# A change to a kernel

A Trainium2 kernel in raw Bass. Each change is traced through the code before it is run; then its result is given, and at the end why.

## The inputs

From the reference program:

~~~python
kernel_name = 'mk_xattn_ffn_d1_seqx_r8_9e6e47'
~~~

The reference program's inputs, by name, type and shape:

~~~text
x: float32 [16, 128, 256]
fside_S2_0: float32 [128]
ctx_2048: float32 [16, 128, 256]
L0_xattn_k: float32 [16, 256]
L0_ffn_Wg: float32 [16, 256]
L0_ffn_W1: float32 [16, 176, 256]
L0_ffn_W3: float32 [16, 176, 256]
L0_ffn_W2: float32 [16, 256, 176]
L0_ffn_Ws1: float32 [352, 256]
L0_ffn_Ws3: float32 [352, 256]
L0_ffn_Ws2: float32 [256, 352]
~~~

## The kernel

This version passes the check below. Parts that the changes do not touch are left out, as marked.

~~~python
from contextlib import ExitStack
import numpy as np
import concourse.bass as bass
from concourse import mybir
ALU = mybir.AluOpType
ACT = mybir.ActivationFunctionType
AX_X = mybir.AxisListType.X
F32 = mybir.dt.float32
BF16 = mybir.dt.bfloat16
I32 = mybir.dt.int32
U32 = mybir.dt.uint32
P = 128
# ... lines 13 to 15 left out
UNITS = B * D // P
# ... lines 17 to 23 left out
HI = INTER // 2
# ... lines 25 to 27 left out
TILES = TOK * TOPK // P + E // 2
# ... lines 29 to 40 left out
DEPTH = 4
LIVE = TILES
LATE = 8
# ... lines 44 to 49 left out
def build(nc, x_d, ctx_d, ctxt_d, ctxr_d, toep_d, bias_d, wg_d, experts_d, ws13_d, ws2_d, out_d):
    rows_d = nc.dram_tensor("rows_scratch", ((E + 1) * REGION, ROW), F32, kind="Internal").ap()
    y_d = nc.dram_tensor("y_scratch", (TOPK * TOK + 2 * E * P, L), F32, kind="Internal").ap()
    with ExitStack() as ctx:
        def sb(name, shape, dt=F32):
            return ctx.enter_context(nc.sbuf_tensor(name, shape, dt))
        def sem(name):
            return ctx.enter_context(nc.semaphore(name))
        heads_ps = [ctx.enter_context(nc.psum_tensor(f"heads{i}", [P, 1024], F32)) for i in range(2)]
        bank = [heads_ps[i // 2][:, i % 2 * 512:(i % 2 + 1) * 512] for i in range(4)]
        bank += [ctx.enter_context(nc.psum_tensor(f"bank{i}", [P, 512], F32)) for i in range(4, 8)]
# ... lines 61 to 87 left out
        before = sb("before", [P, P], BF16)
# ... lines 89 to 101 left out
        tile_e = sb("tile_e", [1, TILES], I32)
# ... lines 103 to 125 left out
        hid_tr = [carve(2 * P)[0:HI, :].rearrange("p (b n) -> p b n", b=2) for _ in range(2)]
# ... lines 127 to 148 left out
        g_ps = bank[5][:, 0:L]
        tr_ps = bank[6][:, 0:L].rearrange("p (b n) -> p b n", b=LB)
        xn_ps = bank[7][:, 0:L].rearrange("p (b n) -> p b n", b=LB)
        logit_ps = bank[7][:, 256:256 + E]
        map_ps = [bank[7][0:1, at:at + TILES] for at in range(0, 5 * TILES, TILES)]
        rank_ps = [bank[i][:, at:at + NE].rearrange("p (t e) -> p t e", e=E) for i, at in
                   ((5, 256), (5, 256), (6, 0), (6, NE))]
        count_ps = bank[6][:, 256:256 + UNITS * E].rearrange("p (t e) -> p t e", e=E)
        up_ps = [bank[i][:, 0:2 * INTER] for i in (0, 1)]
        ht_ps = [bank[i][0:HI, 0:2 * P].rearrange("p (b n) -> p b n", b=2) for i in (2, 3)]
        dn_ps = [bank[i][:, 0:L] for i in (4, 5)]
        xt_ps = [bank[i][:, 0:L].rearrange("p (b n) -> p b n", b=LB) for i in (6, 7)]
        wait_taken = sem("wait_taken")
        toep_in = [sem(f"toep_in{n}") for n in range(4)]
        bias_in, wg_in, wsh_in, w_in = sem("bias_in"), sem("wg_in"), sem("wsh_in"), sem("w_in")
        x_in = [sem(f"x_in{n}") for n in range(5)]
        ctr_in, cn_in, cr_in = ([sem(f"{n}{q}") for q in range(2)] for n in ("ctx_tr_in", "ctx_n_in", "ctx_rep_in"))
        const = sem("const")
        skipw_ready, sums_ready = sem("skipw_ready"), sem("sums_ready")
        m1, q1, e1, p1, b1 = sem("mean1"), sem("square1"), sem("vareps1"), sem("rstd1"), sem("shift1")
        v_ready, vc_ready, vt_ps = sem("v_ready"), sem("vc_ready"), sem("vt_ps")
        kv_ready, kv_even = sem("kv_ready"), sem("kv_even")
        conv_done, prod_ready, even_done, sum_done = sem("conv_done"), sem("prod_ready"), sem("even_done"), sem("sum_done")
        g_done, skip_ready, xa_ready, resid_ready = sem("g_done"), sem("skip_ready"), sem("xa_ready"), sem("resid_ready")
        m2, q2, e2, p2, b2 = sem("mean2"), sem("square2"), sem("vareps2"), sem("rstd2"), sem("shift2")
        row_ready, xt_done, xnt_all = sem("row_ready"), sem("xt_done"), sem("xnt_all")
        logits_done, logits_ready = sem("logits_done"), sem("logits_ready")
        r = sem("route_step")
        counted, pad_ready, owners_ready, map_done = sem("counted"), sem("pad_ready"), sem("owners_ready"), sem("map_done")
        mx_sub, exp_done, sel_ready, rank_done, slots_ready, map_ready, placed = (
            sem("mx_sub"), sem("exp_done"), sem("sel_ready"), sem("rank_done"), sem("slots_ready"), sem("map_ready"), sem("placed"))
        scattered, padded = sem("scattered"), sem("padded")
        s_up, s_silu, s_hid, s_down = sem("shared_up"), sem("shared_silu"), sem("shared_hid"), sem("shared_down")
        rows_in = [sem(f"rows_in{b}") for b in range(DEPTH)]
# ... lines 183 to 188 stand in the diff
        sends_ready, unit_ps, unit_ready = sem("sends_ready"), sem("unit_ps"), sem("unit_ready")
        ten_in = sem("ten_in")
        back_in, last_in = sem("back_in"), [sem(f"last_in{i}") for i in range(4)]
        other_in = [sem(f"other_in{g}") for g in range(MIXED)]
        others_in = [sem(f"others_in{b}") for b in range(DEPTH)]
        added, finished = sem("added"), sem("finished")
        out_sent = sem("out_sent")
        block = ctx.enter_context(nc.Block())
        def v_forward(q):
            part = v[:, q, :]
            return bass.AP(part.tensor, part.offset + P - 1, [list(part.ap[0]), [P, LB], [-1, P]])
        def at_least(eng, s, n):
            if isinstance(n, int) and n <= 0:
                return
            eng.wait_ge(s, n)
        def part(eng):
            eng.sem_inc(wait_taken, 1)
        def routed(eng, step, until):
            for t in range(2 * DEPTH):
                step(t, t % DEPTH, t // DEPTH)
            for t in range(2 * DEPTH, until):
                step(t, t % DEPTH, t // DEPTH)
            static = LIVE - LATE - DEPTH
            with eng.Fori(until // DEPTH, static // DEPTH) as it:
                for b in range(DEPTH):
# ... lines 214 to 219 stand in the diff
            return rows[:, UNITS - LIVE + t, :] if is_late(t) else xg[b]
        def rows_landed(eng, t, b, before):
            if is_late(t):
                eng.wait_ge(late_in[t - LIVE + LATE], 16)
            else:
                eng.wait_ge(rows_in[b], before * 16 + 16)
        def is_mixed(t):
            return isinstance(t, int) and MIXED0 <= t < MIXED0 + MIXED
        C_IDENT, C_SUM, C_BLOCKS, C_ALL = 4, 5, 8, 21
        @block.sync
        def _(sp):
            def load_x(lo, hi, landed):
                sp.dma_start(resid[:, lo:hi, :], x_d[lo:hi].rearrange("u p l -> p u l")).then_inc(landed, 16)
            def load_tr(u):
                if u >= 2:
                    sp.wait_ge(kv_ready, u - 1)
                sp.dma_start(ctx_tr[:, u % 2, :, :].rearrange("p b n -> p (b n)"), ctxt_d[u]).then_inc(ctr_in[u % 2], 16)
            def load_n(u):
                if u >= 2:
                    sp.wait_ge(skip_ready, u - 1)
                    sp.wait_ge(vc_ready, u - 1)
                sp.dma_start(ctx_n[:, u % 2, :], ctx_d[u]).then_inc(cn_in[u % 2], 16)
            def load_rep(u):
                if u >= 2:
                    sp.wait_ge(prod_ready, (u - 1) * 2)
                sp.dma_start(ctx_rep[:, u % 2, :, :].rearrange("p h l -> p (h l)"), ctxr_d[u]).then_inc(cr_in[u % 2], 16)
            def load_expert(e, landed):
                sp.dma_start(experts[:, bass.ds(e, 1), :], experts_d[:, bass.ds(e, 1), :]).then_inc(landed, 16)
            def load_toep(q):
                for part in range(2):
                    h = q * HH + part * HH // 2
                    sp.dma_start(toep[:, h:h + HH // 2, :], toep_d[:, h:h + HH // 2, :]).then_inc(toep_in[2 * q + part], 16)
            load_x(0, 2, x_in[0])
            sp.dma_start(bias_c[:], bias_d).then_inc(bias_in, 16)
# ... lines 254 to 263 left out
            for u in range(2, UNITS):
# ... lines 265 to 269 left out
                elif u == 12:
                    sp.dma_start(ws13[:], ws13_d).then_inc(wsh_in, 16)
                elif u == 13:
# ... lines 273 to 278 left out
            for e in range(E):
                at = sp.value_load(pad_at[0:1, e:e + 1], min_val=0, max_val=E * REGION)
                sp.dma_start(rows_d[bass.ds(at, P)], pad_row[:, 0, :]).then_inc(padded, 16)
            sp.wait_ge(map_ready, 1)
            sp.wait_ge(padded, 16 * (E + 1))
            def gather(t, b, before):
                if not (isinstance(t, int) and t < DEPTH):
                    sp.wait_ge(xtr_ps, t - (DEPTH - 1))
                    sp.wait_ge(taken, t - (DEPTH - 1))
                at = sp.value_load(tile_row[0:1, bass.ds(t, 1)], min_val=0, max_val=E * REGION)
                if isinstance(t, int) and t in (0, DEPTH):
                    need = sp.value_load(tile_need[0:1, t // DEPTH:t // DEPTH + 1], min_val=16 * TOPK * PACED, max_val=16 * TOPK * UNITS)
                    sp.wait_ge(scattered, need)
                if is_mixed(t):
                    sp.dma_start(xg[b][0:HALF], rows_d[bass.ds(at, HALF)]).then_inc(rows_in[b], 16)
                    also = sp.value_load(other_row[0:1, t - MIXED0:t - MIXED0 + 1], min_val=0, max_val=E * REGION + HALF)
                    sp.dma_start(xg[b][HALF:P], rows_d[bass.ds(also, HALF)]).then_inc(others_in[b], 16)
                else:
                    sp.dma_start(xg[b], rows_d[bass.ds(at, P)]).then_inc(rows_in[b], 16)
            def load_other(g):
                if g < 4:
                    sp.wait_ge(s_up, GROUPS * len(CHUNKS))
                elif g < 7:
                    sp.wait_ge(s_down, UNITS)
                e = sp.value_load(other_e[0:1, g:g + 1], min_val=0, max_val=E - 1)
                sp.dma_start(other_mem[g], experts_d[:, bass.ds(e, 1), :].rearrange("p a n -> p (a n)")).then_inc(other_in[g], 16)
            y_v = y_d[0:TOPK * TOK].rearrange("(u p k) l -> p u (k l)", k=TOPK, p=P)
            def sends_of(i, b):
                return sp.value_load(tile_row[0:1, bass.ds(i * DEPTH + (TILES + b), 1)],
                                     min_val=16, max_val=16 * (LIVE // DEPTH))
            def read_back(i, u0, units, into, signal, sends=None):
# ... lines 310 to 313 left out
                sp.dma_start(into.rearrange("p k u l -> p u (k l)"), y_v[:, bass.ds(u0, units), :]).then_inc(signal, 16)
            def send_out(u0, units):
                sp.dma_start(out_d[bass.ds(u0, units)].rearrange("u p l -> p u l"), resid[:, bass.ds(u0, units), :]
                             ).then_inc(out_sent, 16)
            def store(i, u0, units):
                sp.wait_ge(finished, i + 1)
                send_out(u0, units)
# ... lines 321 to 323 left out
            def late_gather(j):
                t = LIVE - LATE + j
                at = sp.value_load(tile_row[0:1, t:t + 1], min_val=0, max_val=E * REGION)
                sp.dma_start(rows[:, UNITS - LATE + j, :], rows_d[bass.ds(at, P)]).then_inc(late_in[j], 16)
            others_at = {5: (0,), 7: (1,), 8: (2,), 9: (3,), 10: (4,), 11: (5,), 13: (6,), 14: (7,)}
            late_at = {25: 0, 27: 1, 29: 2, 31: 3}
            for m in range(4):
                for j in range(8):
                    t = m * 8 + j
                    gathers(m, j, j + 1)
                    if t == 2 * DEPTH - 1:
                        sp.wait_ge(scattered, 16 * TOPK * UNITS)
                    for g in others_at.get(t, ()):
                        load_other(g)
                    if t in late_at:
                        late_gather(late_at[t])
            for b in range(DEPTH):
                gathers(4, b, b + 1)
            sp.wait_ge(sends_ready, 1)
            read_back(0, 0, 2, back, back_in)
            for b in range(DEPTH):
                gathers(4, DEPTH + b, DEPTH + b + 1)
                late_gather(DEPTH + b)
            def round_of(m):
                sends = []
                for b in range(DEPTH):
                    gathers(m, b, b + 1)
                    sends.append(sends_of(m - 4, b))
                store(m - 5, m * 2 - 10, 2)
                read_back(m - 4, m * 2 - 8, 2, back, back_in, sends)
                gathers(m, DEPTH, 2 * DEPTH)
            with sp.Fori(5, 8) as m:
                round_of(m)
            sends = [sends_of(4, b) for b in range(DEPTH)]
            store(3, 6, 2)
            read_back(4, 8, 2, back, back_in, sends)
            read_back(5, 10, 2, back_ten, ten_in)
# ... lines 361 to 367 stand in the diff
                    sp.wait_ge(unit_ready, i // 2 + 1)
                    send_out(12 + i, 1)
                else:
                    store(6 + i // 2, 12 + i, 1)
            sp.wait_ge(out_sent, 16 * 10)
            for b in range(DEPTH):
                sp.wait_ge(y_sent[b], 16 * ((LIVE - 1 - b) // DEPTH + 1))
        @block.scalar
        def _(act):
            def moments(x, ln, u, m, sq, e):
                nc.scalar.activation(spread[:], x, ACT.Identity, scale=-1.0 / L, accum_out=ln[:, u, 0:1]).then_inc(m, 1)
                act.wait_ge(m, u + 1)
                nc.scalar.activation(spread[:], x, ACT.Square, bias=ln[:, u, 0:1], accum_out=ln[:, u, 1:2]
                                     ).then_inc(sq, 1)
                act.wait_ge(sq, u + 1)
                nc.scalar.activation(ln[:, u, 2:3], ln[:, u, 1:2], ACT.Identity, scale=1.0 / L, bias=eps[:]
                                     ).then_inc(e, 1)
            def moments1(u):
                act.wait_ge(x_in[0 if u < 2 else 1 if u < 4 else u // 4 + 1], 16)
                moments(resid[:, u, :], ln1, u, m1, q1, e1)
            def moments2(u):
                act.wait_ge(resid_ready, u + 1)
                moments(resid[:, u, :], ln2, u, m2, q2, e2)
            def shift1(u):
                act.wait_ge(p1, u + 1)
                nc.scalar.activation(ln1[:, u, 4:5], ln1[:, u, 0:1], ACT.Identity, scale=ln1[:, u, 3:4]).then_inc(b1, 1)
            def shift2(u):
                act.wait_ge(p2, u + 1)
                nc.scalar.activation(ln2[:, u, 4:5], ln2[:, u, 0:1], ACT.Identity, scale=ln2[:, u, 3:4]).then_inc(b2, 1)
            def norm1(u):
                act.wait_ge(b1, u + 1)
                if u >= 2:
                    act.wait_ge(vt_ps, u - 1)
                    act.wait_ge(vc_ready, u - 1)
# ... lines 402 to 439 left out
            def src_tr(w, p):
                if not (isinstance(w, int) and w < 2):
# ... lines 442 to 444 left out
            def silu(w, p):
                act.wait_ge(up_done, w + 1)
                if not (isinstance(w, int) and w < 2):
                    act.wait_ge(hid_ready, w - 1)
                nc.scalar.activation(act1[p], up_ps[p][:, 0:INTER], ACT.Silu).then_inc(silu_done, 1)
            def store_y(t, p, b, before):
                act.wait_ge(dn_done, t + 1)
                at_least(act, y_sent[b], before * 16)
                nc.scalar.activation(y_sb[b], dn_ps[p], ACT.Copy).then_inc(y_ready, 1)
            def silu_shared(s):
                rows_c = CHUNKS[s % len(CHUNKS)][1]
                act.wait_ge(s_up, s + 1)
                if s >= 2:
                    act.wait_ge(s_hid, s - 1)
                nc.scalar.activation(act_s[s % 2][0:rows_c, :], bank[2 * (s % 2)][0:rows_c, :], ACT.Silu
                                     ).then_inc(s_silu, 1)
            act.wait_ge(sum_done, UNITS)
            shift2(UNITS - 2)
            norm2(UNITS - 2)
            copy_logits(UNITS - 3)
            moments2(UNITS - 1)
            silu_shared(0)
            shift2(UNITS - 1)
            norm2(UNITS - 1)
            copy_xn(UNITS - 2)
            silu_shared(1)
            copy_logits(UNITS - 2)
            copy_xn(UNITS - 1)
            silu_shared(2)
            copy_logits(UNITS - 1)
            exponentials(BATCHES - 1)
            nc.scalar.preload_act_table(ACT.Silu)
            for s in range(3, GROUPS * len(CHUNKS)):
                silu_shared(s)
            src_tr(0, 0)
            def routed_step(t, b, before):
                p = b % 2
# ... lines 482 to 488 stand in the diff
            for i in range(2):
                act.wait_ge(unit_ps, i + 1)
                nc.scalar.activation(resid[:, 12 + 2 * i, :], unit_sum[i], ACT.Copy).then_inc(unit_ready, 1)
        @block.gpsimd
        def _(pool):
            n = [0]
            def done(ins):
                n[0] += 1
                ins.then_inc(const, 1)
                pool.wait_ge(const, n[0])
            done(nc.gpsimd.memset(neg_half[:], -0.5))
            done(nc.gpsimd.memset(eps[:], EPS))
            done(nc.gpsimd.memset(ident[:], 0.0))
            done(nc.gpsimd.affine_select(out=ident[:], in_=ident[:], compare_op=ALU.not_equal, fill=1.0, base=0,
                                         pattern=[[-1, P]], channel_multiplier=1))
            done(nc.gpsimd.memset(sum_i[:], 0.0))
            done(nc.gpsimd.memset(blocks[:], 1.0))
            bv = blocks[:].rearrange("p (n j) -> p n j", j=C)
            done(nc.gpsimd.affine_select(out=bv, in_=bv, compare_op=ALU.is_ge, fill=0.0, base=0,
                                         pattern=[[-C, P // C], [0, C]], channel_multiplier=1))
            done(nc.gpsimd.affine_select(out=bv, in_=bv, compare_op=ALU.is_ge, fill=0.0, base=C - 1,
                                         pattern=[[C, P // C], [0, C]], channel_multiplier=-1))
            def rstd1(u):
                pool.wait_ge(e1, u + 1)
                nc.gpsimd.tensor_tensor(ln1[:, u, 3:4], ln1[:, u, 2:3], neg_half[:], ALU.pow).then_inc(p1, 1)
            def rstd2(u):
                pool.wait_ge(e2, u + 1)
                nc.gpsimd.tensor_tensor(ln2[:, u, 3:4], ln2[:, u, 2:3], neg_half[:], ALU.pow).then_inc(p2, 1)
            def v_ctx(u):
                pool.wait_ge(v_ready, u + 1)
                if u >= 2:
                    pool.wait_ge(g_done, u - 1)
                pool.wait_ge(cn_in[u % 2], 16 * (u // 2 + 1))
# ... lines 522 to 529 left out
            def scatter(u, choices):
# ... lines 531 to 533 left out
                for k in choices:
                    pool.indirect_dma_start(
                        rows_d, bass.IndirectOffsetOnAxis(ap=slot_i[:, u, k:k + 1].bitcast(U32), axis=0),
                        rows[:, u, :], None).then_inc(scattered, 16)
            def routing_constants():
                done(nc.gpsimd.memset(ones[:], 1.0))
                done(nc.gpsimd.affine_select(out=before[:], in_=ones[:], compare_op=ALU.is_gt, fill=0.0, base=0,
# ... lines 541 to 580 left out
            def send(t, b):
# ... lines 582 to 584 left out
                pool.indirect_dma_start(
                    y_d, bass.IndirectOffsetOnAxis(ap=dest_i[b][:, 0:1].bitcast(U32), axis=0),
                    y_sb[b], None,
                    bounds_check=TOPK * TOK - 1, oob_is_err=False).then_inc(y_sent[b], 16)
            with pool.Fori(0, LIVE // DEPTH) as it:
# ... lines 590 to 592 left out
        def _(dve):
# ... lines 594 to 603 left out
            def kv_half(par):
# ... lines 605 to 607 left out
                for blk in range(LB):
                    for m in range(2):
                        last = nc.vector.tensor_tensor(
                            kv[:, 0, blk, :].rearrange("p (h m i j) -> p h m i j", m=2, i=C, j=C)[:, par::2, m],
                            tr_ps[:, blk, :].rearrange("p (h m i) -> p h m i", m=2, i=C)[:, par::2, m].unsqueeze(3)
                            .to_broadcast([P, HH // 2, C, C]),
                            ctx_tr[:, 0, blk, :].rearrange("p (h m j) -> p h m j", m=2, j=C)[:, par::2, m].unsqueeze(2)
# ... lines 615 to 847 left out
            def tile_map():
# ... lines 849 to 852 left out
                nc.vector.tensor_copy(tile_e[:], map_ps[0])
# ... lines 854 to 861 left out
                    if b >= 1:
                        places(b - 1)
                    less_max(b)
                if b >= 0 and stage == 1:
                    scores(b)
                if b >= 0 and stage == 2:
                    keep_groups(b)
                    choose(b)
                if b >= 0 and stage == 3:
                    choices(b)
                    marks(b)
                product(u, 0)
                if u >= 1:
                    add_x(u - 1)
                if b >= 0 and stage == 3:
                    dve.wait_ge(g_done, u + 1)
                    slot_of_expert(b)
                if u + 1 < UNITS:
                    kv_blocks(u + 1)
                skip_term(u)
                if b >= 0 and stage == 1:
                    groups(b)
                if b >= 0 and stage == 3:
                    slots(b)
                product(u, 1)
            def hidden(t, p, b):
                dve.wait_ge(silu_done, t + 1)
                if not (isinstance(t, int) and t < 2):
                    dve.wait_ge(ht_done, t - 1)
                dve.wait_ge(taken, t + 1)
                nc.vector.scalar_tensor_tensor(hid[p], act1[p], picked[:, b, 0:1], up_ps[p][:, INTER:],
                                               ALU.mult, ALU.mult).then_inc(hid_ready, 1)
            def copy_h(w, p):
                dve.wait_ge(ht_done, w + 1)
# ... lines 896 to 901 stand in the diff
                dve.wait_ge(s_silu, s + 1)
                if g >= 2:
                    dve.wait_ge(s_down, GT * (g - 1))
                nc.vector.tensor_tensor(hid_s[g % 2][0:rows_c, c, :], act_s[s % 2][0:rows_c, :],
                                        bank[2 * (s % 2) + 1][0:rows_c, :], ALU.mult).then_inc(s_hid, 1)
            def add_z(u):
                dve.wait_ge(s_down, u + 1)
                nc.vector.tensor_tensor(resid[:, u, :], dn_ps[u % 2], resid[:, u, :], ALU.add).then_inc(z_added, 1)
            def take(t, b, before):
                src = rows_of(t, b)
                rows_landed(dve, t, b, before)
                if not (isinstance(t, int) and t < DEPTH):
                    dve.wait_ge(dest_ready, t + (1 - DEPTH))
                e = dve.value_load(tile_e[0:1, bass.ds(t, 1)], min_val=0, max_val=E - 1)
                gates = src[:, L:].rearrange("p (i e) -> p i e", e=E)
                if is_mixed(t):
                    dve.wait_ge(others_in[b], (t - MIXED0) // DEPTH * 16 + 16)
                    nc.vector.tensor_copy(picked[0:HALF, b, :].unsqueeze(2), gates[0:HALF, :, bass.ds(e, 1)])
                    e = dve.value_load(other_e[0:1, t - MIXED0:t - MIXED0 + 1], min_val=0, max_val=E - 1)
                    nc.vector.tensor_copy(picked[HALF:P, b, :].unsqueeze(2), gates[HALF:P, :, bass.ds(e, 1)]).then_inc(taken, 1)
                else:
                    nc.vector.tensor_copy(picked[:, b, :].unsqueeze(2), gates[:, :, bass.ds(e, 1)]).then_inc(taken, 1)
            def place(t, b, before):
                at_least(dve, y_sent[b], before * 16)
                nc.vector.tensor_copy(dest_i[b][:, 0:1], picked[:, b, 1:2]).then_inc(dest_ready, 1)
            add_x(UNITS - 1)
            hidden_shared(0)
            keep_groups(2)
            choose(2)
            choices(2)
            marks(2)
            hidden_shared(1)
            places(2)
            hidden_shared(2)
# ... lines 936 to 945 left out
            choose(3)
            choices(3)
            marks(3)
            add_z(2)
            add_z(3)
            hidden_shared(5)
            places(3)
            dve.wait_ge(counted, 1)
            slot_of_expert(3)
            slots(3)
            rows_per_expert()
            hidden_shared(6)
            add_z(4)
            add_z(5)
            tile_starts()
            hidden_shared(7)
            add_z(6)
            add_z(7)
            tile_places()
            mixed_places()
            hidden_shared(8)
            tile_owners()
            hidden_shared(9)
            add_z(8)
            add_z(9)
            tile_lists_of()
            tile_ends()
            hidden_shared(10)
            tile_map()
            hidden_shared(11)
            add_z(10)
            add_z(11)
            last_places()
            add_z(12)
# ... lines 980 to 990 stand in the diff
                    nc.vector.tensor_tensor(mem[:, 0], mem[:, 0], mem[:, 1], ALU.add).then_inc(added, 1)
                if step == 1:
                    nc.vector.tensor_tensor(mem[:, 2], mem[:, 2], mem[:, 3], ALU.add).then_inc(added, 1)
                if step == 2:
                    dve.wait_ge(added, i * 3 + 2)
                    nc.vector.tensor_tensor(mem[:, 0], mem[:, 0], mem[:, 2], ALU.add).then_inc(added, 1)
                if step == 3:
                    dve.wait_ge(added, i * 3 + 3)
                    nc.vector.tensor_tensor(to, to, mem[:, 0], ALU.add).then_inc(finished, 1)
            def add_pair(i, u0, step):
                if step == 0:
                    dve.wait_ge(back_in, i * 16 + 16)
                add_part(i, resid[:, bass.ds(u0, 2), :], back, step)
            def add_ten():
                dve.wait_ge(ten_in, 16)
                for step in range(TOPK):
                    add_part(5, resid[:, 10:12, :], back_ten, step)
            def add_last(i):
                dve.wait_ge(last_in[i], 16)
                for step in range(TOPK):
                    add_part(6 + i // 2, resid[:, 12 + i:13 + i, :], back_last[i], step)
            def steps(m, lo, hi, pair=None, u0=None):
                for j in range(lo, hi):
                    routed_step(m * 8 + j, j % DEPTH, m * 2 + j // DEPTH)
                    if isinstance(m, int) and m == 0 and j in (2, 4):
                        (last_needs if j == 2 else last_counts)()
                    if pair is not None and 3 <= j <= 6:
                        add_pair(pair, u0, j - 3)
            for m in range(4):
                steps(m, 0, 8)
# ... lines 1021 to 1027 stand in the diff
        @block.tensor
        def _(pe):
            def transpose_v(u):
                pe.wait_ge(v_ready, u + 1)
                if u >= 1:
                    pe.wait_ge(kv_ready, u)
                for blk in range(LB):
                    last = nc.tensor.transpose(tr_ps[:, blk, :], v[:, u % 2, blk * P:(blk + 1) * P], ident[:])
                last.then_inc(vt_ps, 1)
            def convolve(u, par):
                q = u % 2
                if par == 0:
                    if u < 2:
                        pe.wait_ge(toep_in[2 * q], 16)
                        pe.wait_ge(toep_in[2 * q + 1], 16)
                    if u == 0:
                        pe.wait_ge(kv_even, 1)
                    else:
                        pe.wait_ge(kv_ready, u + 1)
                elif u == 0:
                    pe.wait_ge(kv_ready, 1)
                if u >= 1:
                    pe.wait_ge(prod_ready, 2 * u - 1 + par)
                for i in range(HH // 2):
                    h = par + 2 * i
                    nc.tensor.matmul(y_ps[par][:, i, :], kv[:, q, 0, h * P:(h + 1) * P], toep[:, q * HH + h, :],
                                     start=True, stop=False)
                    last = nc.tensor.matmul(y_ps[par][:, i, P:], kv[:, q, 1, h * P:(h + 1) * P],
                                            toep[:, q * HH + h, 0:P], start=False, stop=True)
                last.then_inc(conv_done, 1)
            def sums(u, par):
                if u == 0:
                    pe.wait_ge(sums_ready, 2)
                pe.wait_ge(prod_ready, 2 * u + 1 + par)
# ... lines 1062 to 1074 left out
            def transpose_xn(u):
# ... lines 1076 to 1079 left out
                for blk in range(LB):
                    last = nc.tensor.transpose(xn_ps[:, blk, :], rows[:, u, blk * P:(blk + 1) * P], ident[:])
                last.then_inc(xt_done, 1)
            def router(u):
# ... lines 1084 to 1086 left out
                for blk in range(LB):
                    last = nc.tensor.matmul(logit_ps, xn_tr_all[:, u, blk, :], wg[:, blk, :],
                                            start=blk == 0, stop=blk == LB - 1)
                last.then_inc(logits_done, 1)
            def ranks(b):
# ... lines 1092 to 1096 left out
                    pe.wait_ge(kv_ready, UNITS)
                nc.tensor.matmul(rank_ps[b], before[:], sel_bf[:, lo:hi, :], start=True, stop=False)
                for t in range(hi - 1):
                    to = max(t + 1, lo)
                    last = nc.tensor.matmul(rank_ps[b][:, to - lo:, :], ones[:],
                                            sel_bf[:, t:t + 1, :].to_broadcast([P, hi - to, E]),
                                            start=False, stop=t == hi - 2)
                last.then_inc(rank_done, 1)
            pe.wait_ge(const, C_IDENT)
            for _ in range(WARM_UP):
                nc.tensor.transpose(y_ps[1][:, 0, 0:P], ident[:], ident[:])
            transpose_v(0)
            for _ in range(WARM_ON):
                nc.tensor.transpose(y_ps[1][:, 0, 0:P], ident[:], ident[:])
            for u in range(UNITS):
                convolve(u, 0)
                if u >= 1:
                    sums(u - 1, 0)
                    sums(u - 1, 1)
                if u >= ROUTE0 and (u - ROUTE0) % TB == 3:
                    ranks((u - ROUTE0) // TB)
                skip_sum(u)
                if u + 1 < UNITS:
                    transpose_v(u + 1)
                if u >= 2:
                    transpose_xn(u - 2)
                convolve(u, 1)
                if u >= 2:
                    router(u - 2)
            expert_of = [pe.alloc_register(f"expert_of{b}") for b in range(DEPTH)]
            def up_w(e, blk):
                at = blk * 2 * INTER
                return experts[:, bass.ds(e, 1), at:at + 2 * INTER].rearrange("p a n -> p (a n)")
            def down_w(e, c):
# ... lines 1131 to 1137 stand in the diff
                pe.wait_ge(xtr_ready, t + 1)
                if is_mixed(t):
# ... lines 1140 to 1146 stand in the diff
                                         start=blk == 0, stop=blk == LB - 1)
                        last = nc.tensor.matmul(up_ps[p][HALF:P], x_tr[p][:, blk, HALF:P], other_w13[g][:, blk, :],
                                                start=blk == 0, stop=blk == LB - 1)
# ... lines 1150 to 1156 stand in the diff
                                            start=blk == 0, stop=blk == LB - 1)
                last.then_inc(up_done, 1)
            def turn_h(w, p):
                pe.wait_ge(hid_ready, w + 1)
                if not (isinstance(w, int) and w < 2):
                    pe.wait_ge(htr_ready, w - 1)
                for c in range(2):
                    last = nc.tensor.transpose(ht_ps[p][:, c, :], hid[p][:, c * HI:(c + 1) * HI], ident[:])
                last.then_inc(ht_done, 1)
            def turn_x(t, p, b, before):
                src = rows_of(t, b)
                rows_landed(pe, t, b, before)
                if is_mixed(t):
                    pe.wait_ge(others_in[b], (t - MIXED0) // DEPTH * 16 + 16)
                if not (isinstance(t, int) and t < 2):
                    pe.wait_ge(xtr_ready, t - 1)
                for blk in range(LB):
                    last = nc.tensor.transpose(xt_ps[p][:, blk, :], src[:, blk * P:(blk + 1) * P], ident[:])
                last.then_inc(xtr_ps, 1)
            def tile_lists():
                pe.wait_ge(owners_ready, 1)
                pe.wait_ge(logits_ready, UNITS)
                pe.wait_ge(xnt_all, UNITS)
                for i in range(5):
                    last = nc.tensor.transpose(map_ps[i], tmp[0:TILES, 8 + i:9 + i], ident[0:TILES, 0:TILES])
                last.then_inc(map_done, 1)
            def up_shared(s, half=None):
                g, c = divmod(s, len(CHUNKS))
                c0, rows_c = CHUNKS[c]
                if s >= 2:
                    pe.wait_ge(s_hid, s - 1)
                pe.wait_ge(xnt_all, GT * (g + 1))
                for w in (range(2) if half is None else (half,)):
                    for blk in range(LB):
                        last = nc.tensor.matmul(
                            bank[2 * (s % 2) + w][0:rows_c, :].rearrange("p (u n) -> p u n", u=GT),
                            ws13[:, blk, w, c0:c0 + rows_c], xn_tr_all[:, GT * g:GT * (g + 1), blk, :],
                            start=blk == 0, stop=blk == LB - 1)
                if half != 0:
                    last.then_inc(s_up, 1)
            def down_shared(u):
                g, i = divmod(u, GT)
                pe.wait_ge(s_hid, len(CHUNKS) * (g + 1))
                if u >= 2:
                    pe.wait_ge(z_added, u - 1)
                for c, (_, rows_c) in enumerate(CHUNKS):
                    last = nc.tensor.matmul(dn_ps[u % 2], hid_s[g % 2][0:rows_c, c, i * P:(i + 1) * P],
                                            ws2[0:rows_c, c, :], start=c == 0, stop=c == len(CHUNKS) - 1)
                last.then_inc(s_down, 1)
            def down(t, p, b):
# ... lines 1207 to 1215 stand in the diff
                        last = nc.tensor.matmul(dn_ps[p][HALF:P], hid_tr[p][:, c, HALF:P], other_w2[t - MIXED0][:, c, :],
                                                start=c == 0, stop=c == 1)
# ... lines 1218 to 1223 stand in the diff
                last.then_inc(dn_done, 1)
            pe.wait_ge(wsh_in, 48)
            sums(UNITS - 1, 0)
            up_shared(0, 0)
            sums(UNITS - 1, 1)
            up_shared(0, 1)
            transpose_xn(UNITS - 2)
            up_shared(1)
            router(UNITS - 2)
            up_shared(2, 0)
            transpose_xn(UNITS - 1)
            up_shared(2, 1)
            ranks(2)
            router(UNITS - 1)
            up_shared(3)
            pe.wait_ge(xa_ready, UNITS)
            pe.wait_ge(skip_ready, UNITS)
            for s in range(4, GROUPS * len(CHUNKS) + 1):
                g, c = divmod(s - 1, len(CHUNKS))
                last_up = s == GROUPS * len(CHUNKS) - 1
                if last_up:
                    up_shared(s)
                    tile_lists()
                if c < 2:
                    down_shared(GT * (g - 1) + 2 * c)
                    down_shared(GT * (g - 1) + 2 * c + 1)
                if s == 6:
                    ranks(3)
                    nc.tensor.matmul(count_ps, ones[:], sel_bf[:], start=True, stop=True).then_inc(counted, 1)
                if s < GROUPS * len(CHUNKS) and not last_up:
                    up_shared(s)
            down_shared(UNITS - 4)
            down_shared(UNITS - 3)
            pe.wait_ge(w_in, 16 * E)
            pe.wait_ge(map_ready, 1)
            turn_x(0, 0, 0, 0)
            down_shared(UNITS - 2)
            def routed_step(t, b, before):
                p = b % 2
                up(t, p, b)
                if not (isinstance(t, int) and t == LIVE - 1):
# ... lines 1265 to 1274 stand in the diff
            pe.wait_ge(xtr_ready, LIVE)
            for i in range(2):
                pe.wait_ge(last_in[2 * i], 16)
                nc.tensor.matmul(unit_sum[i], ident[:], resid[:, 12 + 2 * i, :], start=True, stop=False)
                for k in range(TOPK):
                    last = nc.tensor.matmul(unit_sum[i], ident[:], back_last[2 * i][:, k, 0, :], start=False, stop=k == TOPK - 1)
                last.then_inc(unit_ps, 1)
def kernel(x, fside_S2_0, ctx_2048, L0_xattn_k, L0_ffn_Wg, L0_ffn_W1, L0_ffn_W3, L0_ffn_W2, L0_ffn_Ws1, L0_ffn_Ws3,
           L0_ffn_Ws2):
    import concourse.bacc as bacc
    from concourse.bass_utils import run_bass_kernel_spmd
    def tiles(a):
        a = np.asarray(a).reshape(B // 2, 2, 2, HH, C, L).transpose(0, 2, 3, 1, 4, 5)
        return a.reshape(UNITS, P, L)
    ctx_u = tiles(ctx_2048)
    ctx_g = np.asarray(ctx_2048).reshape(B // 2, 2, 2, HH, C, L).transpose(0, 2, 1, 4, 3, 5)
    up_w = np.concatenate([np.asarray(L0_ffn_W1), np.asarray(L0_ffn_W3)], axis=1)
    up_s = np.stack([np.asarray(L0_ffn_Ws1), np.asarray(L0_ffn_Ws3)])
    arrays = {
        "x_in": tiles(x),
        "ctx_in": ctx_u,
        "ctxt_in": ctx_u.reshape(UNITS, P, LB, P)[:, :, :, ::-1].transpose(0, 3, 2, 1).reshape(UNITS, P, L),
        "ctxr_in": np.repeat(ctx_g.reshape(UNITS, 2 * C, HH * L), C, axis=1),
        "toep_in": np.lib.stride_tricks.sliding_window_view(
            np.pad(np.asarray(L0_xattn_k), ((0, 0), (P - 1, 0))), L, axis=1).transpose(1, 0, 2),
        "bias_in": np.repeat(np.asarray(fside_S2_0).reshape(2, HH, 1, C), 2, axis=2).reshape(2, P).T,
        "wg_in": np.asarray(L0_ffn_Wg).T.reshape(LB, P, E).transpose(1, 0, 2),
        "experts_in": np.concatenate([
            up_w.reshape(E, 2 * INTER, LB, P).transpose(3, 0, 2, 1).reshape(P, E, W13),
            np.pad(np.asarray(L0_ffn_W2).reshape(E, L, 2, HI).transpose(3, 0, 2, 1).reshape(HI, E, W2),
                   ((0, P - HI), (0, 0), (0, 0)))], axis=2),
        "ws13_in": up_s.reshape(2, SW, LB, P).transpose(3, 2, 0, 1),
        "ws2_in": np.asarray(L0_ffn_Ws2).T,
# ... lines 1308 to 1316 left out
~~~

## The check

Each version is built for the chip and then run in the instruction-level simulator with its race detector on. The run must end, and the outputs must be finite and agree with the reference within bounds. A version can fail by a data race, a semaphore race, a deadlock, NaN or inf, wrong values, a read of memory that it has not written, or a refusal by the build. The simulator fills memory that was never written with NaN and refuses most reads of bytes that still belong to an earlier tile.

## Change 1, to the kernel above

~~~diff
--- before.py
+++ after.py
@@ -183,6 +183,7 @@
         xtr_ps, xtr_ready, up_done, silu_done, hid_ready, ht_done, htr_ready, dn_done = (
             sem("xtr_ps"), sem("xtr_ready"), sem("up_done"), sem("silu_done"), sem("hid_ready"), sem("ht_done"),
             sem("htr_ready"), sem("dn_done"))
+        htr_half = sem("htr_half")
         taken, dest_ready, z_added, y_ready = sem("taken"), sem("dest_ready"), sem("z_added"), sem("y_ready")
         y_sent = [sem(f"y_sent{b}") for b in range(DEPTH)]
         late_in = [sem(f"late_in{j}") for j in range(LATE)]
@@ -214,6 +215,9 @@
                     step(it * DEPTH + b, b, it)
             for t in range(static, LIVE):
                 step(t, t % DEPTH, t // DEPTH)
+        SHORT = LIVE - LATE
+        def is_short(t):
+            return isinstance(t, int) and t >= SHORT
         def is_late(t):
             return isinstance(t, int) and t >= LIVE - LATE
         def rows_of(t, b):
@@ -361,7 +365,8 @@
             sends = {i: [sends_of(i, b) for b in range(DEPTH)] for i in LAST_SPAN}
             for i in range(4):
                 read_back(LAST_SPAN[i], 12 + i, 1, back_last[i], last_in[i], sends[LAST_SPAN[i]])
-            store(4, 8, 2)
+                if i == 0:
+                    store(4, 8, 2)
             store(5, 10, 2)
             for i in range(4):
                 if i % 2 == 0:
@@ -482,7 +487,9 @@
                 silu(t, p)
                 if not (isinstance(t, int) and t == LIVE - 1):
                     src_tr(t + 1, 1 - p)
-                if not (isinstance(t, int) and t == 0):
+                if not (isinstance(t, int) and t < 2) and not (is_short(t) and t > SHORT):
+                    store_y(t - 2, p, (b - 2) % DEPTH, before if b >= 2 else before - 1)
+                if is_short(t):
                     store_y(t - 1, 1 - p, (b - 1) % DEPTH, before if b >= 1 else before - 1)
             routed(act, routed_step, 2 * DEPTH)
             store_y(LIVE - 1, (LIVE - 1) % 2, (LIVE - 1) % DEPTH, (LIVE - 1) // DEPTH)
@@ -896,6 +903,11 @@
                 if not (isinstance(w, int) and w < 2):
                     dve.wait_ge(dn_done, w - 1)
                 nc.vector.tensor_copy(hid_tr[p], ht_ps[p]).then_inc(htr_ready, 1)
+            def copy_h_halves(w, p):
+                dve.wait_ge(ht_done, w + 1)
+                dve.wait_ge(dn_done, w - 1)
+                nc.vector.tensor_copy(hid_tr[p][:, 0, :], ht_ps[p][:, 0, :]).then_inc(htr_half, 1)
+                nc.vector.tensor_copy(hid_tr[p][:, 1, :], ht_ps[p][:, 1, :]).then_inc(htr_ready, 1)
             def hidden_shared(s):
                 g, c = divmod(s, len(CHUNKS))
                 rows_c = CHUNKS[c][1]
@@ -980,11 +992,13 @@
             add_z(13)
             def routed_step(t, b, before):
                 take(t, b, before)
-                if not (isinstance(t, int) and t == 0):
-                    copy_h(t - 1, 1 - b % 2)
+                if is_short(t):
+                    copy_h_halves(t - 1, 1 - b % 2)
                 hidden(t, b % 2, b)
                 if isinstance(t, int) and t < 2:
                     add_z(UNITS - 2 + t)
+                if not (isinstance(t, int) and t == 0) and not is_short(t):
+                    copy_h(t - 1, 1 - b % 2)
                 place(t, b, before)
             def add_part(i, to, mem, step):
                 if step == 0:
@@ -1021,7 +1035,7 @@
             with dve.Fori(4, 8) as m:
                 steps(m, 0, 8, m - 4, m * 2 - 8)
             steps(8, 0, 8, 4, 8)
-            copy_h(LIVE - 1, (LIVE - 1) % 2)
+            copy_h_halves(LIVE - 1, (LIVE - 1) % 2)
             add_ten()
             add_last(1)
             add_last(3)
@@ -1131,7 +1145,8 @@
                 at = W13 + c * L
                 return experts[0:HI, bass.ds(e, 1), at:at + L].rearrange("p a n -> p (a n)")
             def up(t, p, b):
-                pe.reg_load(expert_of[b], tile_e[0:1, bass.ds(t, 1)])
+                if not is_short(t) or t == SHORT:
+                    pe.reg_load(expert_of[b], tile_e[0:1, bass.ds(t, 1)])
                 e = pe.snap(expert_of[b], min_val=0, max_val=E - 1)
                 if not (isinstance(t, int) and t < 2):
                     pe.wait_ge(hid_ready, t - 1)
@@ -1140,7 +1155,7 @@
                     g = t - MIXED0
                     pe.wait_ge(other_in[g], 16)
                     for blk in range(LB):
-                        if blk == 1:
+                        if blk == 1 and is_short(t):
                             turn_h(t - 1, 1 - p)
                         nc.tensor.matmul(up_ps[p][0:HALF], x_tr[p][:, blk, 0:HALF],
                                          up_w(e, blk),
@@ -1150,7 +1165,7 @@
                     last.then_inc(up_done, 1)
                     return
                 for blk in range(LB):
-                    if blk == 1 and not (isinstance(t, int) and t == 0):
+                    if blk == 1 and is_short(t):
                         turn_h(t - 1, 1 - p)
                     last = nc.tensor.matmul(up_ps[p], x_tr[p][:, blk, :],
                                             up_w(e, blk),
@@ -1207,9 +1222,12 @@
                 e = pe.snap(expert_of[b], min_val=0, max_val=E - 1)
                 if not (isinstance(t, int) and t < 2):
                     pe.wait_ge(y_ready, t - 1)
-                pe.wait_ge(htr_ready, t + 1)
+                half = is_short(t + 1)
+                pe.wait_ge(*((htr_half, t + 2 - SHORT) if half else (htr_ready, t + 1)))
                 if is_mixed(t):
                     for c in range(2):
+                        if half and c == 1:
+                            pe.wait_ge(htr_ready, t + 1)
                         nc.tensor.matmul(dn_ps[p][0:HALF], hid_tr[p][:, c, 0:HALF],
                                          down_w(e, c),
                                          start=c == 0, stop=c == 1)
@@ -1218,6 +1236,8 @@
                     last.then_inc(dn_done, 1)
                     return
                 for c in range(2):
+                    if half and c == 1:
+                        pe.wait_ge(htr_ready, t + 1)
                     last = nc.tensor.matmul(dn_ps[p], hid_tr[p][:, c, :],
                                             down_w(e, c),
                                             start=c == 0, stop=c == 1)
@@ -1265,10 +1285,16 @@
                     turn_x(t + 1, 1 - p, (b + 1) % DEPTH, before + 1 if b == DEPTH - 1 else before)
                 if isinstance(t, int) and t == 0:
                     down_shared(UNITS - 1)
-                else:
-                    if isinstance(t, int) and t < 3:
-                        pe.wait_ge(z_added, UNITS - 2 + t)
+                elif not (isinstance(t, int) and t == 1) and not (is_short(t) and t > SHORT):
+                    if isinstance(t, int) and t < 4:
+                        pe.wait_ge(z_added, UNITS - 3 + t)
+                    down(t - 2, p, (b - 2) % DEPTH)
+                if is_short(t):
+                    if t + 1 < LIVE:
+                        pe.reg_load(expert_of[(b + 1) % DEPTH], tile_e[0:1, bass.ds(t + 1, 1)])
                     down(t - 1, 1 - p, (b - 1) % DEPTH)
+                elif not (isinstance(t, int) and t == 0):
+                    turn_h(t - 1, 1 - p)
             routed(pe, routed_step, MIXED0 + MIXED + DEPTH)
             turn_h(LIVE - 1, (LIVE - 1) % 2)
             down(LIVE - 1, (LIVE - 1) % 2, (LIVE - 1) % DEPTH)
~~~

### Trace

1. Hunks in order.
 - A new semaphore `htr_half`.
 - `SHORT = LIVE - LATE` and `is_short`, which is true only for Python ints.
 - Sync: `store(4, 8, 2)` moves from after four read-backs to after the first.
 - Scalar: `store_y` lags two tiles before SHORT, both `t-2` and `t-1` run at SHORT, and it lags one after that.
 - Vector: `copy_h_halves` (`hid_tr`, `ht_ps` in banks 2 and 3), and `copy_h` moves behind `hidden` for non-short tiles. The final copy is in halves.
 - Tensor: `up` loads its register itself only up to SHORT, and `turn_h` sits inside `up` only for short tiles. `down` waits `htr_half`, then `htr_ready`. The step has `down(t-2)` and a trailing `turn_h(t-1)`.

2. Constants. `steps(8, 0, 8, 4, 8)` ends the vector stream, so its tiles are 64 to 71 and LIVE is 72. LATE is 8, so SHORT is 64. Vector sees t as an int from 64 on. `routed` makes t an int from `static = LIVE - LATE - DEPTH` = 60 on. All three engines therefore switch at the same tile, and no dynamic trip can hold a short tile.

3. New counter. `copy_h_halves` runs for w=63 at t=64, then 64 to 70, then 71 after the loop: nine increments. `down(63)` waits `htr_half, t + 2 - SHORT` = 1, and `down(71)` waits 9. `is_short(t + 1)` is false for `down(62)`, which waits `htr_ready` 63, supplied by `copy_h(62)` at vector step 63. Both counters have one incrementing engine and rise in tile order, so no different increments can meet a wait.

4. First trips, tensor.
 - t=0: `up(0)`, `turn_x(1)`, `down_shared(15)`, no `turn_h`.
 - t=1: `up(1)`, `turn_x(2)`, no `down`, `turn_h(0)`.
 - t=2: `up(2)`, `turn_x(3)`, `z_added` 15, `down(0)`, `turn_h(1)`.
 - t=3: `z_added` 16, `down(1)`.
 Can `down(0)` overwrite bank 4 before the shared sum leaves it? `down_shared(14)` used `dn_ps[0]`, and `add_z(14)` makes `z_added` 15, so 15 is the right value. Bank 5 gets 16 the same way. `add_z(15)` runs at vector step 1 ahead of `copy_h(0)` and needs `s_down` 16 from tensor step 0.

5. Is there a cycle in the steady part, at t=40?
 - `up(40)` needs `hid_ready` 39, from vector step 38.
 - `down(38)` needs `htr_ready` 39, from `copy_h(38)` in vector step 39, which needs `ht_done` 39, from `turn_h(38)` at the end of tensor step 39.
 - `turn_h(39)` needs `hid_ready` 40, from vector step 39, where `hidden(39)` now precedes `copy_h(38)`.
 - `hidden(40)` needs `ht_done` 39 and `silu(40)`.
 - Scalar step 40 does `silu(40)`, `src_tr(41)` (fed by `turn_x(41)`), then `store_y(38)`, fed by `down(38)`.
 - `down(38)` needs `y_ready` 37, which `store_y(36)` gave in scalar step 38.
 Every wait points to an earlier item. `place(40)` needs the send of tile 36, whose `store_y` is in scalar step 38 and whose copy is in vector step 37, so it closes too.

6. Reuse of buffers. `copy_h(39)` writes `hid_tr[1]` after `dn_done` 38, which covers `down(37)`, the last reader. `turn_h(39)` writes bank 3 after `htr_ready` 38, which covers `copy_h(37)`. `hidden(40)` overwrites `hid[0]` after `ht_done` 39, which covers `turn_h(38)`. `down(38)` writes bank 4 after `y_ready` 37, which covers the read of tile 36. The wider lag breaks none of these parities.

7. Seam at 63 and 64.
 - Tensor 63: `down(61)`, `turn_h(62)`. Tensor 64: `up(64)` with `turn_h(63)` inside, `turn_x(65)`, `down(62)`, `down(63)`. Tensor 65: `turn_h(64)` inside `up`, `down(64)`.
 - Vector 63: `hidden(63)`, `copy_h(62)`. Vector 64: halves of 63, then `hidden(64)`.
 - Halves of 63 need `ht_done` 64 (inside `up(64)`) and `dn_done` 62 (`down(61)`).
 - Does `turn_h(63)` inside `up(64)` wait for something behind it? It needs `hid_ready` 64 and `htr_ready` 62, both from vector step 63 or before; vector step 63 needs `ht_done` 63 from the end of tensor step 63.
 - Scalar 64 does `store_y(62)` then `store_y(63)`; `down(63)` needs `y_ready` 62, from `store_y(61)` in scalar step 63.
 - From 65 on only `store_y(t - 1)` runs, and the final call stores 71. No tile is skipped or doubled.

8. Half copies. `down` with c=0 reads only `hid_tr[p][:, 0, :]`, after `htr_half`; c=1 waits `htr_ready, t + 1`. Could `turn_h(65)` write bank 3 while the first half of 63 is still being read? It waits `htr_ready` 64, from the second half, and tensor has already waited `htr_half` 1 for `down(63)` in its step 64. That closes without leaning on completion order. The waits between two accumulating matmuls leave the bank's bits alone, since nothing else writes that dn bank meanwhile.

9. Registers. `down(t-2)` snaps `expert_of[(b - 2) % DEPTH]`, which is next reloaded by `up(t+2)`. In the short part the preload goes to `(b + 1) % DEPTH`, whose previous tile t-3 has had its `down`; the next two `down`s use slots b-1 and b. `up(64)` loads itself, 65 to 71 are loaded at step t-1, and `t + 1 < LIVE` stops the last. The snap follows each load.
 Mixed tiles: `until` is `MIXED0 + MIXED + DEPTH`, so the first dynamic `down(t-2)` is two tiles past the last mixed one, and `is_mixed` never misses one.

10. `store_y` slots. At t=4, b=0, before=1: slot 2, before 0. At t=6: slot 0, before 1, which is tile 4. This matches `t // DEPTH`.

11. Sync queue. `store(4, 8, 2)` waits `finished` 5, given by `add_pair(4, ...)` at vector t=70. By then all gathers and late gathers are issued, and `read_back(4, ...)` precedes it. Vector reaches 70 without `last_in`, which only `add_last` and the tensor tail await. So holding back three read-backs cannot close a cycle.
 One subtler point: `down(X)` now follows `turn_x(X+3)`, so a blocked `read_back(m - 4)`, with gathers issued up to 8m+3, can await tile 8m at most, one less than before. Pair 0 at m=4 has 32 tiles of room, and pair 3 at m=7 has 56, while half of the rows are due. The table values come from left-out lines, and the average leaves a wide margin.

12. Which old regions `back_last` and the carves overlay is left out. `unit_sum` is guarded by `xtr_ready, LIVE`, which is unchanged. The tensor tail `turn_h(71)`, `down(71)` matches the last half copy, which needs `dn_done` 70 from `down(69)` at step 70.

13. Weighing. No wait, count or slot was found wrong. The riskiest new access is the c=0 matmul of `down` reading a half-filled `hid_tr`; the `htr_half` wait before it covers the half that it reads, and `pe.wait_ge(htr_ready, t + 1)` before c=1 covers the other half. The residual risk is the one-tile-longer lookahead against the read-back pacing. The forecast is that the check will be passed.

Verdict before the run: it passes the check (chance of passing: 86 in 100).

### Result

The version passed the check.

## Why change 1 passed

A near version deadlocked:

~~~text
DeadlockException: Deadlock detected!
simulate(): machine quiescent with 5 timeline(s) still parked — deadlock:
  Core 0: PE waits for DVE, DVE waits for ACT, ACT waits for PE.
  The program has branches, so an instruction said to be still to come may never run.
  Core 0: PE is stuck at I-9154 (FusedRegOps, just before kernel.py:1244): htr_half (Sem182) is 0 and must be >= 1. DVE I-5247 (TensorCopy, kernel.py:909) would add 1, but comes 45 instructions after I-5134, where DVE is stuck; 8 more instructions would add to it.
[cut]
~~~

From that version to this one:

~~~diff
--- before.py
+++ after.py
@@ -184,5 +184,5 @@
             sem("xtr_ps"), sem("xtr_ready"), sem("up_done"), sem("silu_done"), sem("hid_ready"), sem("ht_done"),
             sem("htr_ready"), sem("dn_done"))
-        ht_half, htr_half = sem("ht_half"), sem("htr_half")
+        htr_half = sem("htr_half")
         taken, dest_ready, z_added, y_ready = sem("taken"), sem("dest_ready"), sem("z_added"), sem("y_ready")
         y_sent = [sem(f"y_sent{b}") for b in range(DEPTH)]
@@ -216,5 +216,5 @@
             for t in range(static, LIVE):
                 step(t, t % DEPTH, t // DEPTH)
-        SHORT = LIVE - LATE - DEPTH
+        SHORT = LIVE - LATE
         def is_short(t):
             return isinstance(t, int) and t >= SHORT
@@ -905,8 +905,7 @@
                 nc.vector.tensor_copy(hid_tr[p], ht_ps[p]).then_inc(htr_ready, 1)
             def copy_h_halves(w, p):
-                dve.wait_ge(ht_half, w + 2 - SHORT)
+                dve.wait_ge(ht_done, w + 1)
                 dve.wait_ge(dn_done, w - 1)
                 nc.vector.tensor_copy(hid_tr[p][:, 0, :], ht_ps[p][:, 0, :]).then_inc(htr_half, 1)
-                dve.wait_ge(ht_done, w + 1)
                 nc.vector.tensor_copy(hid_tr[p][:, 1, :], ht_ps[p][:, 1, :]).then_inc(htr_ready, 1)
             def hidden_shared(s):
@@ -1179,6 +1178,4 @@
                 for c in range(2):
                     last = nc.tensor.transpose(ht_ps[p][:, c, :], hid[p][:, c * HI:(c + 1) * HI], ident[:])
-                    if c == 0 and is_short(w + 1):
-                        last.then_inc(ht_half, 1)
                 last.then_inc(ht_done, 1)
             def turn_x(t, p, b, before):
~~~

The riskiest place is where the engines switch to half copies. Tensor and Scalar run `routed`, where t is an int from `static = LIVE - LATE - DEPTH`, that is 60. Vector's `with dve.Fori(4, 8) as m` covers tiles 32 to 63 with a dynamic t, so its `is_short` is false there whatever SHORT says. After that loop `steps(8, 0, 8, 4, 8)` gives it ints again, 64 to 71. `SHORT = LIVE - LATE` = 64 makes all switch together: `down(63)` waits `htr_half` 1, and `copy_h_halves(63)` supplies it in Vector step 64.

The near version had `SHORT = LIVE - LATE - DEPTH`. Tensor's `down(59)` then waits `htr_half` for 59 + 2 - 60 = 1, while Vector still runs `copy_h`, which raises only `htr_ready`. The message agrees: `htr_half` is 0, and one copy plus "8 more" are to come. That is nine, tiles 63 to 71, where 59 to 71 would need thirteen. Vector is likely held in `hidden(61)`: it needs `silu(61)`, which needs `up(61)` behind the stuck Tensor wait. The rule comes from the code: a Python-time predicate must select the same tiles on the signalling and the waiting engine. Behaviour on a chip is not run.

The trace in hindsight. The forecast was right. Step 2 decided it: Vector's ints resume at 64 after the dynamic loop, SHORT is 64, and "no dynamic trip can hold a short tile". Step 3's nine increments match the count that the near version's message gives.

Step 9 is false at "the first dynamic `down(t-2)` is two tiles past the last mixed one": with `MIXED0 + MIXED + DEPTH` as t, it handles `MIXED0 + MIXED + 2`, three tiles past `MIXED0 + MIXED - 1`. Its conclusion stands.

Step 11 rested on left-out table values and estimated the margin for read-back pacing; the pass settles that doubt for the tested inputs in the simulator only. Step 12 left the overlays of `back_last` open; no fault was reported there.

To carry over. When a change picks a path by `isinstance(t, int)` in code traced separately for several engines, work out for each engine which tiles are ints, and check that the threshold lies where the signalling and the waiting engine both see ints.
